# A change to a kernel

A Trainium2 kernel in raw Bass. Each change is traced through the code before it is run; then its result is given, and at the end why.

## The inputs

The reference program's inputs, by name, type and shape:

~~~text
L0_attn_a_x: float32 [4, 1024, 128]
L0_attn_a_Wk: float32 [128, 128]
L0_attn_a_Wq: float32 [128, 128]
L0_attn_a_Wv: float32 [128, 128]
L0_attn_a_Wo: float32 [128, 128]
L0_attn_a_bo: float32 [128]
L0_attn_a_kln_w: float32 [8]
L0_attn_a_kln_b: float32 [8]
L0_attn_a_qln_w: float32 [8]
L0_attn_a_qln_b: float32 [8]
L0_attn_b_ternary_factor_u: float32 [1024, 128]
L0_attn_b_ternary_factor_v: float32 [1024, 128]
L0_ffn_ln1_g: float32 [128]
L0_ffn_ln1_b: float32 [128]
L0_ffn_attn_w: float32 [128, 128]
L0_ffn_ln2_g: float32 [128]
L0_ffn_ln2_b: float32 [128]
L0_ffn_gate_w: float32 [8, 128]
L0_ffn_gate_proj: float32 [8, 512, 128]
L0_ffn_up_proj: float32 [8, 512, 128]
L0_ffn_down_proj: float32 [8, 128, 512]
~~~

## The kernel

This version passes the check below. Parts that the changes do not touch are left out, as marked.

~~~python
from contextlib import ExitStack
import concourse.bass as bass
from concourse import mybir
F32 = mybir.dt.float32
F32R = mybir.dt.float32r
BF16 = mybir.dt.bfloat16
U32 = mybir.dt.uint32
I32 = mybir.dt.int32
ALU = mybir.AluOpType
ACT = mybir.ActivationFunctionType
AX = mybir.AxisListType
P = 128
BATCH, SEQ, DIM = 4, 1024, 128
TILES = SEQ // P
ALL = BATCH * TILES
HALF = 512
EPS = 1e-5
HEADS, HD = 16, 8
GROUP = 4
GROUPS = HEADS // GROUP
STACK = P // GROUP
MASKED = -1e30
CH, RANK = 16, 64
MSG_SCALE = 0.03125
EXPERTS, INTER = 8, 512
BLOCKS = INTER // P
UNITS = EXPERTS * BLOCKS
GTOK = 4
TOP = 2
UNROLL = 8
HALVES = 2
FULL_NB = TOP * ALL // HALVES - (EXPERTS - 1)
HALF_NB = TOP * ALL // HALVES + EXPERTS - 1
NB = TOP * ALL + EXPERTS - 1
RING = 4
# ... lines 36 to 41 stand in the diff
    return bass.DynSlice(start, size)
class Link:
    def __init__(self, eng, sem, base=0):
        self.eng, self.sem, self.base, self.n = eng, sem, base, 0
    def __call__(self, ins):
        self.n += 1
        ins.then_inc(self.sem, 1)
        self.eng.wait_ge(self.sem, self.base + self.n)
def row_moments(dve, link, stats, mean, spread, work, tiles, spread_twice=None):
# ... lines 51 to 53 left out
    link(dve.scalar_tensor_tensor(out=work, in0=work, scalar=0.25, in1=work, op0=ALU.mult, op1=ALU.mult))
    link(dve.tensor_tensor(spread, stats[:, 0:tiles, 2], stats[:, 0:tiles, 5], ALU.add))
    link(dve.scalar_tensor_tensor(out=spread, in0=spread, scalar=1.0 / DIM, in1=work, op0=ALU.mult, op1=ALU.add))
# ... lines 57 to 61 left out
def half_columns(a):
    n = ALL // HALVES
    return slice(a * n, (a + 1) * n), slice(2 * a * n, (2 * a + 1) * n), slice((2 * a + 1) * n, (2 * a + 2) * n)
def half_moments(dve, link, k, a):
    mine, plain, twice = half_columns(a)
    return row_moments(dve, link, k["stats"][:, mine, :], k["x_mean"][:, mine], k["x_dev"][:, plain], k["x_work"][:, :],
                       ALL // HALVES, k["x_dev"][:, twice])
def half_deviations(act, k, a):
    _, plain, twice = half_columns(a)
    both = k["x_dev"][:, plain.start:twice.stop]
    return act.activation(both, both, ACT.Sqrt)
def half_scales(dve, link, k, a):
    mine, plain, twice = half_columns(a)
    both = slice(plain.start, twice.stop)
    link(dve.reciprocal(k["x_rstd"][:, both], k["x_dev"][:, both]))
    return dve.scalar_tensor_tensor(out=k["x_away"][:, mine], in0=k["x_mean"][:, mine], scalar=-1.0, in1=k["x_rstd"][:, twice],
                                    op0=ALU.mult, op1=ALU.mult)
# ... lines 79 to 81 left out
def clear_semaphores(nc, sems, drained=True):
    with nc.Block(no_gpsimd_drain=not drained) as block:
        @block.gpsimd
        def _(pool):
# ... lines 86 to 92 left out
def setup_phase(nc, d, k):
    with ExitStack() as ctx, ExitStack() as phase:
        def sb(name, shape, dt=F32):
            return ctx.enter_context(nc.sbuf_tensor(name, shape, dt))
        sems = []
        def sem(name):
            sems.append(ctx.enter_context(nc.semaphore(name)))
            return sems[-1]
        small_raw = sb("small_raw", [P, 2, DIM])
# ... lines 102 to 104 left out
        vec_rows = ctx.enter_context(nc.psum_tensor("vec_rows", [P, HALF], F32))
        small_turned = ctx.enter_context(nc.psum_tensor("small_turned", [P, HALF], F32))
        row_numbers = ctx.enter_context(nc.psum_tensor("row_numbers", [P, HALF], F32))
        x_in, attn_in, small_in, vec_in, col_in = (
            sem(n) for n in ("x_in", "attn_in", "small_in", "vec_in", "col_in"))
        ident_zero, ident_done, consts_done, ones_done, ident16_done, vec_full, small_full, copied = (
# ... lines 111 to 118 stand in the diff
            sp.dma_start(k["x"][:, 0:TILES * DIM].rearrange("p (n e) -> p n e", e=DIM),
                         d["x"][0].rearrange("(n p) e -> p n e", p=P)).then_inc(x_in, 16)
            for i, name in enumerate(("qln_w", "qln_b", "kln_w", "kln_b")):
# ... lines 122 to 124 left out
            for i, name in enumerate(("Wq", "Wk", "Wv")):
                sp.dma_start(k["w_qkv"][:, i * DIM:(i + 1) * DIM], d[name]).then_inc(attn_in, 16)
            sp.dma_start(k["w_o"][:, :], d["Wo"]).then_inc(attn_in, 16)
            sp.dma_start(small_raw[:, 0, :], d["attn_w"]).then_inc(small_in, 16)
            sp.dma_start(small_raw[0:EXPERTS, 1, :], d["gate_w"]).then_inc(small_in, 16)
            for i, name in enumerate(("ln1_g", "ln1_b", "ln2_g", "ln2_b")):
                sp.dma_start(k["ln_cols"][:, i:i + 1], d[name].rearrange("(p a) -> p a", a=1)).then_inc(col_in, 16)
            sp.wait_ge(x_in, 16)
            sp.wait_ge(attn_in, 64)
            sp.wait_ge(col_in, 64)
# ... lines 135 to 142 stand in the diff
            pool.memset(k["mask"][:, :], 0.0).then_inc(ident_zero, 1)
            pool.wait_ge(ident_zero, 2)
            pool.affine_select(out=k["ident"][:, :], in_=k["ident"][:, :], compare_op=ALU.not_equal, fill=1.0,
                               base=0, pattern=[[-1, P]], channel_multiplier=1).then_inc(ident_done, 1)
            pool.affine_select(out=k["mask"][:, :], in_=k["mask"][:, :], compare_op=ALU.is_ge, fill=MASKED,
                               base=0, pattern=[[-1, P]], channel_multiplier=1).then_inc(consts_done, 1)
            pool.memset(k["clear_rows"][:, :, :], 0.0).then_inc(clear_zero, 1)
            pool.memset(k["ones"][:, :], 1.0).then_inc(below_ones, 1)
            pool.memset(k["below"][:, :], 1.0).then_inc(below_ones, 1)
# ... lines 152 to 157 stand in the diff
            pool.memset(k["k_st"][:, :, :, 3 * HD:3 * HD + 2], 1.0)
        @block.vector
        def _(dve):
            dve.memset(ones_row[:, :], 1.0).then_inc(ones_done, 1)
            dve.wait_ge(ident_done, 1)
            dve.tensor_copy(k["ident16"][:, :], k["ident"][:, :]).then_inc(ident16_done, 1)
# ... lines 164 to 166 left out
            dve.memset(k["k_apart1"][:, :, :].bitcast(F32), 0.0).then_inc(other_zero, 1)
# ... lines 168 to 170 left out
            dve.tensor_copy(k["bo_rows"][:, :], vec_rows[:, 4 * HD:4 * HD + DIM]).then_inc(copied, 1)
            dve.wait_ge(attn_in, 64)
            by_head = k["w_qkv"][:, 0:2 * DIM].rearrange("p (h s) -> p h s", s=HD)
            dve.tensor_reduce(head_sums[:, :], by_head, AX.X, ALU.add).then_inc(centre, 1)
# ... lines 175 to 184 left out
            ins.then_inc(copied, 1)
        @block.tensor
        def _(pe):
# ... lines 188 to 192 left out
            pe.transpose(small_turned[:, 0:DIM], small_raw[:, 0, :], k["ident"][:, :])
            pe.transpose(small_turned[:, DIM:DIM + EXPERTS], small_raw[0:EXPERTS, 1, :],
                         k["ident"][0:EXPERTS, 0:EXPERTS]).then_inc(small_full, 1)
            pe.wait_ge(below_done, 1)
# ... lines 197 to 202 stand in the diff
    RINGS = 6
    HALVES_OF = 2
# ... lines 205 to 210 left out
    with ExitStack() as ctx, ExitStack() as phase:
        def sb(name, shape, dt=F32):
            return ctx.enter_context(nc.sbuf_tensor(name, shape, dt))
        sems = []
        def sem(name):
            sems.append(ctx.enter_context(nc.semaphore(name)))
            return sems[-1]
# ... lines 218 to 240 left out
        o_acc = ctx.enter_context(nc.psum_tensor("a_o_acc", [P, SEQ], F32))
        x_in, rows_clear, link_sem, var_ready, dev_ready, z_ready, stack_ready, shift_ready = (
# ... lines 243 to 272 left out
        SCORES, MAXES = list(score_units()), list(max_units())
# ... lines 274 to 744 left out
        def _(dve):
# ... lines 746 to 823 left out
            def normalise(u, link, g, n):
                src = u.next()
                u.wait_full(dve)
                mine = slice(n * HALF_T, (n + 1) * HALF_T)
                o = src[:, :].rearrange("p (t h s) -> p t h s", t=HALF_T, s=STACK)
                link(dve.reciprocal(o_den[:, mine, :], o[:, :, :, HD]))
                dve.tensor_tensor(o_tok[:, mine, g * GROUP:(g + 1) * GROUP, :], o[:, :, :, 0:HD],
                                  o_den[:, mine, :].unsqueeze(3).broadcast_to([P, HALF_T, GROUP, HD]), ALU.mult).then_inc(u.free(), 1)
# ... lines 832 to 902 left out
            before = link.n
# ... lines 904 to 923 left out
def moe_phase(nc, d, k, name, first_time, out_dram=None):
    GROUPS_ALL = ALL // GTOK
    HALF_GROUPS = GROUPS_ALL // HALVES
    COLS = GTOK * DIM
    DOWNS = EXPERTS
    CHUNKS = 3 * EXPERTS
    RAWS = 12
    FACTOR_PARTS = CH * DIM // HALF
    HALF_TILES = ALL // HALVES
# ... lines 933 to 938 stand in the diff
    with ExitStack() as ctx, ExitStack() as phase:
        def sb(n, shape, dt=F32):
            return ctx.enter_context(nc.sbuf_tensor(f"{name}_{n}", shape, dt))
        sems = []
        def sem(n):
            sems.append(ctx.enter_context(nc.semaphore(f"{name}_{n}")))
            return sems[-1]
        def pair(n):
            return [ctx.enter_context(nc.psum_tensor(f"{name}_{n}{i}", [P, HALF], F32)) for i in range(2)]
# ... lines 948 to 954 stand in the diff
        rank = sb("rank", [P, EXPERTS])
        blocks_int = sb("blocks_int", [P, EXPERTS], U32)
        parts, reach0, reach1 = (sb(n, [P, 2, EXPERTS]) for n in ("parts", "reach0", "reach1"))
        rest, open_rows, jump = (sb(n, [P, EXPERTS]) for n in ("rest", "open_rows", "jump"))
        firsts = sb("firsts", [P, ZONES, EXPERTS])
# ... lines 960 to 981 left out
        norm, normT = inner, silu
        gate, up, out = pair("gate"), pair("up"), pair("out")
        inner_turn = out
        t_turn, y_ps = (ctx.enter_context(nc.psum_tensor(f"{name}_{n}", [P, HALF], F32)) for n in ("t_turn", "y_ps"))
        tally = [t_turn, y_ps]
        raw_in = [sem(f"raw_in{i}") for i in range(RAWS)]
        weight_full, weight_hi, weight_free, down_taken = (
# ... lines 989 to 995 stand in the diff
        chosen_ready, counts_full, places_ready, table_ready, x_summed = (
            sem(n) for n in ("chosen_ready", "counts_full", "places_ready", "table_ready", "x_summed"))
# ... lines 998 to 1007 left out
        landed = [sem(f"landed{g}") for g in range(GROUPS_ALL)]
# ... lines 1009 to 1013 left out
        PIECE = UNITS * P // PIECES
# ... lines 1015 to 1017 left out
        factor_bank = gate + up
        factors = k["uv"][:, :].rearrange("p (c z) -> p c z", z=DIM)
        block = phase.enter_context(nc.Block(no_gpsimd_drain=first_time))
        def chunk(c):
            if c < DOWNS:
# ... lines 1023 to 1037 stand in the diff
        def _(sp):
            if not first_time:
                for i, w in enumerate(prepared):
                    for n in range(PIECES):
                        cols = slice(n * PIECE, (n + 1) * PIECE)
                        sp.dma_start(w[:, cols].bitcast(F32), k["weights"][i][:, cols].bitcast(F32)).then_inc(weights_in, 16)
            for c in range(CHUNKS if first_time else 0):
                e, mat, _ = chunk(c)
# ... lines 1046 to 1055 left out
            def keep_weights(piece):
                i, n = divmod(piece, KEPT)
                cols = slice(n * HALF, (n + 1) * HALF)
# ... lines 1059 to 1061 left out
            def bring_back(a):
# ... lines 1063 to 1065 left out
                rows = back_rows[0:DUMP, :].rearrange("(t p n) e -> p t n e", p=P, n=TOP)
                for g in range(HALF_GROUPS):
                    at = a * HALF_TILES + g * GTOK
# ... lines 1069 to 1094 left out
            def store(g):
                rows = out_dram.rearrange("b (n p) e -> p (b n) e", p=P)
                x = k["x"][:, :].rearrange("p (n e) -> p n e", e=DIM)
                sp.wait_ge(token_done, GTOK * (g + 1))
                sp.dma_start(rows[:, g * GTOK:(g + 1) * GTOK, :], x[:, g * GTOK:(g + 1) * GTOK, :]).then_inc(out_stored, 16)
# ... lines 1100 to 1102 left out
            if out_dram is not None:
# ... lines 1104 to 1106 left out
                sp.wait_ge(out_stored, 16 * GROUPS_ALL)
        @block.tensor
        def _(pe):
            def turn_weight(c):
                pe.wait_ge(raw_in[c % RAWS], 16 * (c // RAWS + 1))
                if c >= DOWNS + 2:
                    pe.wait_ge(weight_free, c - 1 - DOWNS)
                elif c >= 2:
                    pe.wait_ge(down_taken, c - 1)
# ... lines 1116 to 1150 stand in the diff
                flat = chosen[:, tiles(a), :].rearrange("p t e -> p (t e)")
# ... lines 1152 to 1159 stand in the diff
            count(0)
# ... lines 1161 to 1168 stand in the diff
                pe.wait_ge(down_taken, DOWNS)
                pe.wait_ge(factors_scaled, 1)
                for i in range(FACTOR_PARTS):
                    for j in range(HALF // DIM):
                        at = i * HALF + j * DIM
                        mm = pe.transpose(factor_bank[i][:, j * P:(j + 1) * P], k["uv"][:, at:at + DIM], k["ident"][:, :])
                    mm.then_inc(factors_turned, 1)
# ... lines 1176 to 1179 left out
            def turn_rows(b):
                pe.wait_ge(loaded[b % UNROLL], 16 * (b // UNROLL + 1))
                pe.transpose(t_turn[:, 0:P], t_rows[b % UNROLL][:, 0:DIM], k["ident"][:, :]).then_inc(t_turned, 1)
            def products(to, w, e, i):
                cols = ds(e * INTER, INTER)
# ... lines 1185 to 1187 left out
            def turn_inner(b):
# ... lines 1189 to 1192 left out
                for ib in range(BLOCKS):
                    mm = pe.transpose(inner_turn[p][:, ib * P:(ib + 1) * P], inner[p][:, ib * P:(ib + 1) * P], k["ident"][:, :])
                mm.then_inc(inner_turned, 1)
            def down(b, e):
# ... lines 1197 to 1200 left out
                for ib in range(BLOCKS):
                    mm = pe.matmul(y_ps[:, 0:DIM], innerT[p][:, ib * P:(ib + 1) * P], w_down[:, ds(e * INTER + ib * DIM, DIM)],
# ... lines 1203 to 1208 left out
            for b in range(NB):
# ... lines 1210 to 1220 left out
                products(gate[p], 0, e, p).then_inc(gate_full, 1)
                if b >= 2:
                    pe.wait_ge(inner_ready[p], b // 2)
                products(up[p], 1, e, p).then_inc(up_full, 1)
# ... lines 1225 to 1231 left out
        def _(act):
            def normalise(g):
# ... lines 1234 to 1252 stand in the diff
                if mat == 2:
# ... lines 1254 to 1289 stand in the diff
                for i in range(FACTOR_PARTS):
                    act.wait_ge(factors_turned, i + 1)
                    act.copy(k["uvT"][:, i * HALF:(i + 1) * HALF], factor_bank[i][:, :]).then_inc(factors_kept, 1)
            act.wait_ge(gap_ready, 1)
            act.activation(ratio[:, :], second[:, :], ACT.Exp).then_inc(ratio_ready, 1)
            def high_rows(b):
# ... lines 1296 to 1298 left out
                act.copy(t_hi[b % 2][:, :], t32[b % 2][:, :]).then_inc(t_hi_ready, 1)
            def copy_turned(b):
# ... lines 1301 to 1304 left out
                act.copy(innerT[p][:, :], inner_turn[p][:, :]).then_inc(innerT_ready[p], 1)
            high_rows(0)
            for b in range(NB):
# ... lines 1308 to 1313 left out
                act.activation(silu[p][:, :], gate[p][:, :], ACT.Silu).then_inc(silu_ready[p], 1)
# ... lines 1315 to 1317 left out
            if first_time:
                act.wait_ge(var_ready, 4)
                act.activation(k["x_dev"][:, tiles(0)], k["x_dev"][:, tiles(0)], ACT.Sqrt).then_inc(dev_ready, 1)
        @block.gpsimd
        def _(pool):
            def by_tile(tiles_of_x, g):
                return tiles_of_x[:, g * COLS:(g + 1) * COLS].rearrange("p (t e) -> p t e", e=DIM)
            def over_row(column):
                return column.unsqueeze(2).broadcast_to([P, GTOK, DIM])
            def centre(g):
# ... lines 1328 to 1337 stand in the diff
                t, n = a * HALF_TILES + j // TOP, j % TOP
                pool.indirect_dma_start(sent_rows[:, :], bass.IndirectOffsetOnAxis(ap=row_of[:, n, t:t + 1], axis=0),
                                        norm_all[:, t, :], None).then_inc(sent[a], 16)
            def scatter(n):
                pool.wait_ge(y_ready, n + 1)
# ... lines 1343 to 1351 stand in the diff
                scatter(n)
                if LEAD + n < SENT:
                    send(1, LEAD + n)
# ... lines 1355 to 1361 stand in the diff
        def _(dve):
            link = Link(dve, link_sem)
            for e in range(EXPERTS):
                ins = dve.memset(rank[:, e:e + 1], float(EXPERTS - e))
            link(ins)
            flat_stats = k["stats"][:, :, :].rearrange("p t s -> p (t s)")
            def stats_of(src, at):
                return dve.bn_stats(flat_stats[:, ds(at * 6, 6)], src[:, ds(at * DIM, DIM)])
            def group_stats(src, g):
                for t in range(GTOK):
                    ins = stats_of(src, g * GTOK + t)
                return ins
            def weight_low(c):
# ... lines 1375 to 1428 stand in the diff
                link(dve.tensor_reduce(top, values, AX.X, ALU.max))
                link(dve.tensor_tensor(dst, values, over_experts(top), ALU.is_equal))
                ranks = rank[:, :].unsqueeze(1).broadcast_to([P, HALF_TILES, EXPERTS])
                link(dve.tensor_tensor(dst, dst, ranks, ALU.mult))
                link(dve.tensor_reduce(at, dst, AX.X, ALU.max))
                link(dve.tensor_tensor(dst, dst, over_experts(at), ALU.is_equal))
            def route(a):
                mine = tiles(a)
                values, ours, others = logits[:, mine, :], pick[:, mine, :], other[:, mine, :]
# ... lines 1438 to 1499 left out
                numbers = tally[a][:, 2 * FLAT:2 * FLAT + NB].unsqueeze(2).broadcast_to(bounds)
                starts = firsts[:, :, :].rearrange("p n e -> p (n e)").unsqueeze(1).broadcast_to(bounds)
                link(dve.tensor_tensor(at_block[:, :, :], numbers, starts, ALU.is_ge))
                link(dve.tensor_reduce(expert_sum[:, :], at_block[:, :, :], AX.X, ALU.add))
                for _ in range(ZONES - 1):
                    link(dve.tensor_scalar(zone[:, :], expert_sum[:, :], float(EXPERTS), -float(EXPERTS), ALU.is_gt, ALU.mult))
# ... lines 1506 to 1516 stand in the diff
            dve.wait_ge(ratio_ready, 1)
            link(dve.tensor_scalar(share[:, :], ratio[:, :], 1.0, None, ALU.add))
            link(dve.reciprocal(share[:, :], share[:, :]))
            link(dve.tensor_tensor(ratio[:, :], ratio[:, :], share[:, :], ALU.mult))
            def rows_in(b):
# ... lines 1522 to 1525 left out
                dve.tensor_scalar(t32[p][:, :], t_turn[:, 0:P], k["ln_cols"][:, 2:3], k["ln_cols"][:, 3:4],
                                  ALU.mult, ALU.add).then_inc(t32_ready, 1)
                dve.scalar_tensor_tensor(out=goes_to[slot][:, :], in0=t_rows[slot][:, DIM + 1:DIM + 2], scalar=code_of[:, b:b + 1],
                                         in1=t_rows[slot][:, DIM:DIM + 1], op0=ALU.not_equal, op1=ALU.add).then_inc(goes_ready, 1)
                dve.wait_ge(t_hi_ready, b + 1)
                dve.tensor_tensor(t_lo[p][:, :], t32[p][:, :], t_hi[p][:, :].bitcast(F32), ALU.subtract).then_inc(t_lo_ready, 1)
# ... lines 1532 to 1579 left out
                dve.reciprocal(k["x_rstd"][:, tiles(0)], k["x_dev"][:, tiles(0)])
# ... lines 1581 to 1588 left out
def message_phase(nc, k):
    PAIRS = TILES // 2
    SIDE = TILES // 2
    MOVES = 16
    CHANNELS = BATCH * CH
    LATE = ALL // HALVES
    GROUPS_LATE = (ALL - LATE) // GTOK
    ADDING = {(0, 0): 0, (0, 1): 1, (0, CH - 1): 2, (1, 0): 3}
    with ExitStack() as ctx, ExitStack() as phase:
        def sb(n, shape, dt=F32):
            return ctx.enter_context(nc.sbuf_tensor(f"m_{n}", shape, dt))
        sems = []
        def sem(n):
            sems.append(ctx.enter_context(nc.semaphore(f"m_{n}")))
            return sems[-1]
        def ps(n, width):
            return ctx.enter_context(nc.psum_tensor(f"m_{n}", [P, width], F32))
# ... lines 1606 to 1625 left out
        link_sem, var_ready, dev_ready, z_ready, z_full, zT_high, zT_ready = (
            sem(n) for n in ("link", "var_ready", "dev_ready", "z_ready", "z_full", "zT_high", "zT_ready"))
# ... lines 1628 to 1901 left out
                pool.tensor_tensor(fin_hi[:, :, :], fin_w[:, :, :], k["ones"][:, :].unsqueeze(1).broadcast_to([P, 2, DIM]), ALU.mult).then_inc(fin_high, 1)
# ... lines 1903 to 1914 left out
        def _(dve):
# ... lines 1916 to 1940 left out
            def normalise(b):
                if b == BATCH // HALVES:
                    scale(1)
                if b:
                    dve.wait_ge(z_full, 2 * b)
                means, rstds = (k["x_mean"], k["x_rstd"]) if b < BATCH // HALVES else (mean, rstd)
                for t in range(TILES):
                    n = b * TILES + t
                    ins = dve.tensor_scalar(z[:, t, :], k["x"][:, n * DIM:(n + 1) * DIM], means[:, n:n + 1], rstds[:, n:n + 1],
                                            ALU.subtract, ALU.mult)
                    if t % 4 == 3:
                        ins.then_inc(z_ready, 1)
# ... lines 1953 to 1973 left out
            def empty_sources(n, g):
                dve.wait_ge(v1_high, 2 * n + g + 1)
                cols = slice(g * 2 * P, (g + 1) * 2 * P)
# ... lines 1977 to 2049 left out
def hybrid_kernel(nc, d, out):
    def allocate(ctx, k, shapes):
        for name, (shape, dt) in shapes.items():
# ... lines 2053 to 2058 left out
    with ExitStack() as whole:
        for name in ("f1", "f2"):
            k["sent", name] = [whole.enter_context(nc.semaphore(f"{name}_sent{i}")) for i in range(HALVES)]
            k["scattered", name] = [whole.enter_context(nc.semaphore(f"{name}_scattered{i}")) for i in range(RING)]
# ... lines 2063 to 2069 stand in the diff
        with ExitStack() as attention:
            allocate(attention, k, {"ident16": ([P, P], BF16), "mask": ([P, P], BF16),
                                    "w_qkv": ([P, 3 * DIM], F32), "w_o": ([P, DIM], F32),
# ... lines 2073 to 2105 left out
~~~

## The check

Each version is built for the chip and then run in the instruction-level simulator with its race detector on. The run must end, and the outputs must be finite and agree with the reference within bounds. A version can fail by a data race, a semaphore race, a deadlock, NaN or inf, wrong values, a read of memory that it has not written, or a refusal by the build. The simulator fills memory that was never written with NaN and refuses most reads of bytes that still belong to an earlier tile.

## Change 1, to the kernel above

~~~diff
--- before.py
+++ after.py
@@ -36,6 +36,7 @@
 ROW = DIM + 2
 DUMP = TOP * ALL * P
 CLEARED = range(0, NB, RING)
+HEAD_COLS = DIM + 2 * EXPERTS
 def scattered_by(blocks, i):
     return 16 * len(range(i, blocks, RING))
 def ds(start, size):
@@ -111,8 +112,16 @@
             sem(n) for n in ("ident_zero", "ident_done", "consts_done", "ones_done", "ident16_done", "vec_full", "small_full", "copied"))
         below_ones, below_done, clear_zero, rows_counted, row_doubled = (
             sem(n) for n in ("below_ones", "below_done", "clear_zero", "rows_counted", "row_doubled"))
-        centre, apart_zero, other_zero = (sem(n) for n in ("centre", "apart_zero", "other_zero"))
+        centre, apart_zero, other_zero, plain_zero = (sem(n) for n in ("centre", "apart_zero", "other_zero", "plain_zero"))
         head_sums = sb("head_sums", [P, 2 * HEADS])
+        centring, folding, constant_row = (sb(n, [P, P]) for n in ("centring", "folding", "constant_row"))
+        plain_w, gained_w = (sb(n, [P, HEAD_COLS]) for n in ("plain_w", "gained_w"))
+        gate_parts = sb("gate_parts", [P, 2, EXPERTS])
+        gate_ps, weight_ps = (ctx.enter_context(nc.psum_tensor(n, [P, HALF], F32)) for n in ("gate_ps", "weight_ps"))
+        centring_part, centring_done, folding_done, row_zero, row_done = (
+            sem(n) for n in ("centring_part", "centring_done", "folding_done", "row_zero", "row_done"))
+        plain_done, parts_done, gates_full, gates_done, folded_full, folded_done, gained_done, weights_full = (
+            sem(n) for n in ("plain_done", "parts_done", "gates_full", "gates_done", "folded_full", "folded_done", "gained_done", "weights_full"))
         block = phase.enter_context(nc.Block())
         @block.sync
         def _(sp):
@@ -135,8 +144,24 @@
         @block.scalar
         def _(act):
             act.wait_ge(small_full, 1)
-            act.copy(k["attn_wT"][:, :], small_turned[:, 0:DIM])
-            act.copy(k["gate_wT"][:, :], small_turned[:, DIM:DIM + EXPERTS]).then_inc(copied, 1)
+            act.wait_ge(col_in, 64)
+            act.wait_ge(plain_zero, 1)
+            gains, biases = (k["ln_cols"][:, i:i + 1] for i in (2, 3))
+            for i, column in enumerate((gains, biases)):
+                ins = act.activation(gate_parts[:, i, :], small_turned[:, DIM:DIM + EXPERTS], ACT.Identity, scale=column)
+            ins.then_inc(parts_done, 1)
+            act.copy(plain_w[:, 0:DIM], small_turned[:, 0:DIM])
+            act.wait_ge(row_zero, 1)
+            act.copy(constant_row[:, P - 1:P], k["ln_cols"][:, 1:2]).then_inc(row_done, 1)
+            act.wait_ge(gates_full, 1)
+            act.copy(gained_w[:, DIM + EXPERTS:], gate_ps[:, 0:EXPERTS]).then_inc(gates_done, 1)
+            act.copy(k["gate_bias"][:, :], gate_ps[:, EXPERTS:2 * EXPERTS])
+            act.wait_ge(folded_full, 1)
+            act.copy(plain_w[:, DIM:DIM + EXPERTS], gate_ps[:, 2 * EXPERTS:3 * EXPERTS]).then_inc(folded_done, 1)
+            act.wait_ge(folded_done, 1)
+            act.activation(gained_w[:, 0:DIM + EXPERTS], plain_w[:, 0:DIM + EXPERTS], ACT.Identity, scale=k["ln_cols"][:, 0:1]).then_inc(gained_done, 1)
+            act.wait_ge(weights_full, 1)
+            act.copy(k["head_w"][:, :], weight_ps[:, 0:HEAD_COLS]).then_inc(copied, 1)
         @block.gpsimd
         def _(pool):
             pool.memset(k["ident"][:, :], 0.0).then_inc(ident_zero, 1)
@@ -152,6 +177,15 @@
             pool.wait_ge(below_ones, 2)
             pool.affine_select(out=k["below"][:, :], in_=k["below"][:, :], compare_op=ALU.is_ge, fill=0.0,
                                base=-1, pattern=[[1, P]], channel_multiplier=-1).then_inc(below_done, 1)
+            pool.memset(plain_w[:, DIM + EXPERTS:], 0.0).then_inc(plain_zero, 1)
+            pool.memset(constant_row[:, :], 0.0).then_inc(row_zero, 1)
+            pool.tensor_scalar(centring[:, :], k["ones"][:, :], -1.0 / DIM, None, ALU.mult).then_inc(centring_part, 1)
+            pool.wait_ge(centring_part, 1)
+            pool.tensor_tensor(centring[:, :], centring[:, :], k["ident"][:, :], ALU.add).then_inc(centring_done, 1)
+            pool.affine_select(out=folding[:, :], in_=k["ident"][:, :], compare_op=ALU.not_equal, fill=-1.0,
+                               base=-(P - 1), pattern=[[0, P]], channel_multiplier=1).then_inc(centring_part, 1)
+            pool.wait_ge(centring_part, 2)
+            pool.memset(folding[:, P - 1:P], 0.0).then_inc(folding_done, 1)
             pool.memset(k["k_apart0"][:, :, :].bitcast(F32), 0.0)
             pool.memset(k["k_st"][:, :, :, :], 0.0).then_inc(apart_zero, 1)
             pool.wait_ge(apart_zero, 1)
@@ -197,6 +231,17 @@
             pe.matmul(row_numbers[:, 0:1], k["below"][:, :], k["ones"][:, 0:1], start=True, stop=True)
             pe.matmul(row_numbers[:, 1:1 + ALL], k["ones"][:, :], k["below"][:, 0:ALL],
                       start=True, stop=True).then_inc(rows_counted, 1)
+            pe.wait_ge(centring_done, 1)
+            pe.wait_ge(parts_done, 1)
+            pe.matmul(gate_ps[:, 0:EXPERTS], centring[:, :], gate_parts[:, 0, :], start=True, stop=True)
+            pe.matmul(gate_ps[:, EXPERTS:2 * EXPERTS], k["ones"][:, :], gate_parts[:, 1, :], start=True, stop=True).then_inc(gates_full, 1)
+            pe.wait_ge(gates_done, 1)
+            pe.matmul(gate_ps[:, 2 * EXPERTS:3 * EXPERTS], small_raw[:, 0, :], gained_w[:, DIM + EXPERTS:], start=True, stop=True).then_inc(folded_full, 1)
+            pe.wait_ge(folding_done, 1)
+            pe.wait_ge(row_done, 1)
+            pe.wait_ge(gained_done, 1)
+            pe.matmul(weight_ps[:, 0:HEAD_COLS], folding[:, :], gained_w[:, :], start=True, stop=False)
+            pe.matmul(weight_ps[:, 0:HEAD_COLS], constant_row[:, :], plain_w[:, :], start=False, stop=True).then_inc(weights_full, 1)
         phase.close()
         clear_semaphores(nc, sems)
 def attention_phase(nc, d, k):
@@ -933,6 +978,7 @@
     FLAT = HALF_TILES * EXPERTS
     SENT = TOP * HALF_TILES
     LEAD = 14
+    PAIRS = GTOK // 2
     SUM_PARTS = 2 * GROUPS_ALL
     SUMS_FROM, BACK_AFTER, ADDS_FROM, ADDS_PAIR = 18, HALF_NB + 12, HALF_NB + 7, 3
     ZONES = 3
@@ -948,7 +994,8 @@
         LAST = ALL - TILES
         mean2, work2, spread2, dev2, rstd2 = (sb(n, [P, HALF_TILES]) for n in ("mean2", "work2", "spread2", "dev2", "rstd2"))
         h = sb("h", [P, ALL * DIM])
-        y_away = sb("y_away", [P, HALF_TILES])
+        away2, slope = (sb(n, [P, HALF_TILES]) for n in ("away2", "slope"))
+        raw_logits = sb("raw_logits", [P, ALL, 2 * EXPERTS])
         norm_all = sb("norm_all", [P, ALL, ROW])
         logits, pick, other, chosen = (sb(n, [P, ALL, EXPERTS]) for n in ("logits", "pick", "other", "chosen"))
         count0, count1, place = (sb(n, [P, HALF_TILES, EXPERTS]) for n in ("count0", "count1", "place"))
@@ -989,7 +1036,7 @@
             sem(n) for n in ("weight_full", "weight_hi", "weight_free", "down_taken"))
         link_sem, stats_done, var_ready, dev_ready, scale_ready = (
             sem(n) for n in ("link", "stats_done", "var_ready", "dev_ready", "scale_ready"))
-        last_stats, y_part, late_y_done = (sem(n) for n in ("last_stats", "y_part", "late_y_done"))
+        last_stats, y_part, added, second_scaled = (sem(n) for n in ("last_stats", "y_part", "added", "second_scaled"))
         y_done, norm_ready, turn_full, normT_ready, product_full, product_free = (
             sem(n) for n in ("y_done", "norm_ready", "turn_full", "normT_ready", "product_full", "product_free"))
         norm_kept, gap_ready, ratio_ready = (sem(n) for n in ("norm_kept", "gap_ready", "ratio_ready"))
@@ -1023,15 +1070,15 @@
                 return c, 2, slice(c * INTER, (c + 1) * INTER)
             e, mat = divmod(c - DOWNS, 2)
             return e, mat, slice(e * INTER, (e + 1) * INTER)
-        def beside(a, turn_no, g):
+        def beside(a, i):
             if not (a and first_time):
                 return range(0)
-            at = DOWNS + 2 * (turn_no * HALF_GROUPS + g)
-            return range(at, at + 2)
+            at = DOWNS + 4 * i
+            return range(at, at + 4)
         def groups(a):
             return range(a * HALF_GROUPS, (a + 1) * HALF_GROUPS)
-        def step_of(a, turn_no, g):
-            return (2 * a + turn_no) * HALF_GROUPS + g - a * HALF_GROUPS
+        def pair_tiles(g, j):
+            return slice(g * GTOK + 2 * j, g * GTOK + 2 * j + 2)
         def tiles(a):
             return slice(a * HALF_TILES, (a + 1) * HALF_TILES)
         @block.sync
@@ -1116,35 +1163,29 @@
                 for j in range(BLOCKS):
                     mm = pe.transpose(out[c % 2][:, j * P:(j + 1) * P], raw[c % RAWS][:, j * P:(j + 1) * P], k["ident"][:, :])
                 mm.then_inc(weight_full, 1)
-            def head(a, turn_no):
-                w = k[("attn_wT", "gate_wT")[turn_no]]
-                cols = w.shape[1]
+            def head(a):
                 def turn_group(g):
-                    q = step_of(a, turn_no, g)
-                    if turn_no:
-                        pe.wait_ge(norm_kept, g + 1)
-                    else:
-                        pe.wait_ge(norm_ready, g + 1)
-                    if q >= 2:
-                        pe.wait_ge(normT_ready, q - 1)
+                    pe.wait_ge(norm_ready, g + 1)
+                    if g >= 2:
+                        pe.wait_ge(normT_ready, g - 1)
                     for t in range(GTOK):
-                        src = norm_all[:, g * GTOK + t, 0:DIM] if turn_no else norm[g % 2][:, t * DIM:(t + 1) * DIM]
-                        mm = pe.transpose(gate[g % 2][:, t * P:(t + 1) * P], src, k["ident"][:, :])
+                        mm = pe.transpose(gate[g % 2][:, t * P:(t + 1) * P], norm[g % 2][:, t * DIM:(t + 1) * DIM], k["ident"][:, :])
                     mm.then_inc(turn_full, 1)
                 mine = groups(a)
                 turn_group(mine[0])
                 for i, g in enumerate(mine):
                     if g + 1 in mine:
                         turn_group(g + 1)
-                    q = step_of(a, turn_no, g)
-                    pe.wait_ge(normT_ready, q + 1)
-                    if q >= 2:
-                        pe.wait_ge(product_free, q - 1)
-                    for t in range(GTOK):
-                        mm = pe.matmul(up[g % 2][:, t * cols:(t + 1) * cols], normT[g % 2][:, t * P:(t + 1) * P], w[:, :],
-                                       start=True, stop=True)
-                    mm.then_inc(product_full, 1)
-                    for c in beside(a, turn_no, i):
+                    pe.wait_ge(normT_ready, g + 1)
+                    for j in range(PAIRS):
+                        if g:
+                            pe.wait_ge(product_free, PAIRS * (g - 1) + j + 1)
+                        for t in range(2):
+                            at = (2 * j + t) * P
+                            mm = pe.matmul(up[j][:, t * HEAD_COLS:(t + 1) * HEAD_COLS], normT[g % 2][:, at:at + P], k["head_w"][:, :],
+                                           start=True, stop=True)
+                        mm.then_inc(product_full, 1)
+                    for c in beside(a, i):
                         turn_weight(c)
             def count(a):
                 pe.wait_ge(chosen_ready, a + 1)
@@ -1152,8 +1193,7 @@
                 pe.matmul(tally[a][:, 0:FLAT], k["below"][:, :], flat, start=True, stop=True)
                 pe.matmul(tally[a][:, FLAT:2 * FLAT], k["ones"][:, :], flat, start=True, stop=True)
                 pe.matmul(tally[a][:, 2 * FLAT:2 * FLAT + P], k["ones"][:, :], k["below"][:, :], start=True, stop=True).then_inc(counts_full, 1)
-            head(0, 0)
-            head(0, 1)
+            head(0)
             if first_time:
                 for c in range(DOWNS // 2):
                     turn_weight(c)
@@ -1161,8 +1201,7 @@
             if first_time:
                 for c in range(DOWNS // 2, DOWNS):
                     turn_weight(c)
-            head(1, 0)
-            head(1, 1)
+            head(1)
             count(1)
             if first_time:
                 pe.wait_ge(weight_free, CHUNKS - DOWNS)
@@ -1234,19 +1273,20 @@
                 a = g // HALF_GROUPS
                 twice = half_columns(a)[2].start - a * HALF_TILES
                 if g >= 2:
-                    before = g - 2
-                    act.wait_ge(turn_full, step_of(before // HALF_GROUPS, 0, before) + 1)
+                    act.wait_ge(turn_full, g - 1)
                 for t in range(GTOK):
                     at = g * GTOK + t
                     ins = act.activation(norm[g % 2][:, t * DIM:(t + 1) * DIM], k["x"][:, at * DIM:(at + 1) * DIM], ACT.Identity,
                                          bias=k["x_away"][:, at:at + 1], scale=k["x_rstd"][:, twice + at:twice + at + 1])
                 ins.then_inc(norm_ready, 1)
-            def plain_rows(g):
-                plain = half_columns(1)[1].start - HALF_TILES
-                for t in range(g * GTOK, (g + 1) * GTOK):
-                    ins = act.activation(h[:, t * DIM:(t + 1) * DIM], k["x"][:, t * DIM:(t + 1) * DIM], ACT.Identity,
-                                         bias=y_away[:, t - HALF_TILES:t - HALF_TILES + 1], scale=k["x_rstd"][:, plain + t:plain + t + 1])
-                ins.then_inc(late_y_done, 1)
+            def keep_rows(a):
+                act.wait_ge(second_scaled, a + 1)
+                for g in groups(a):
+                    for t in range(GTOK):
+                        at, mine = g * GTOK + t, g * GTOK + t - a * HALF_TILES
+                        ins = act.activation(norm_all[:, at, 0:DIM], h[:, at * DIM:(at + 1) * DIM], ACT.Identity,
+                                             bias=away2[:, mine:mine + 1], scale=rstd2[:, mine:mine + 1])
+                    ins.then_inc(norm_kept, 1)
             def weight_high(c):
                 _, mat, cols = chunk(c)
                 act.wait_ge(weight_full, c + 1)
@@ -1254,36 +1294,32 @@
                     act.copy(w_down[:, cols], out[c % 2][:, :]).then_inc(down_taken, 1)
                 else:
                     act.copy(w_hi[mat][:, cols], out[c % 2][:, :]).then_inc(weight_hi, 1)
-            def head(a, turn_no):
-                if turn_no:
-                    act.wait_ge(var_ready, 1 + 2 * a)
-                    act.activation(dev2[:, :], spread2[:, :], ACT.Sqrt).then_inc(dev_ready, 1)
+            def head(a):
                 mine = groups(a)
-                if not turn_no:
-                    if a:
-                        act.wait_ge(scale_ready, 1)
-                    for g in mine[:2]:
-                        normalise(g)
+                if a:
+                    act.wait_ge(scale_ready, 1)
+                for g in mine[:2]:
+                    normalise(g)
                 for i, g in enumerate(mine):
-                    act.wait_ge(turn_full, step_of(a, turn_no, g) + 1)
-                    act.activation(normT[g % 2][:, :], gate[g % 2][:, :], ACT.Identity, bias=k["ln_cols"][:, 2 * turn_no + 1:2 * turn_no + 2],
-                                   scale=k["ln_cols"][:, 2 * turn_no:2 * turn_no + 1]).then_inc(normT_ready, 1)
-                    if not turn_no and g + 2 in mine:
+                    act.wait_ge(turn_full, g + 1)
+                    act.activation(normT[g % 2][:, :], gate[g % 2][:, :], ACT.Identity, bias=k["ident"][:, P - 1:P],
+                                   scale=k["below"][:, P - 1:P]).then_inc(normT_ready, 1)
+                    if g + 2 in mine:
                         normalise(g + 2)
-                    if not turn_no and a:
-                        plain_rows(g)
-                    if turn_no and not a and i == 1:
-                        act.wait_ge(var_ready, 2)
+                    if not a and not i:
+                        act.wait_ge(var_ready, 1)
                         half_deviations(act, k, 1).then_inc(dev_ready, 1)
-                    for c in beside(a, turn_no, i):
+                    for c in beside(a, i):
                         weight_high(c)
-            head(0, 0)
-            head(0, 1)
+                act.wait_ge(var_ready, 2 + a)
+                act.activation(dev2[:, :], spread2[:, :], ACT.Sqrt).then_inc(dev_ready, 1)
+            head(0)
+            keep_rows(0)
             if first_time:
                 for c in range(DOWNS):
                     weight_high(c)
-            head(1, 0)
-            head(1, 1)
+            head(1)
+            keep_rows(1)
             if first_time:
                 act.wait_ge(factors_in, 32)
                 act.activation(k["uv"][:, :], k["uv"][:, :], ACT.Identity, scale=MSG_SCALE).then_inc(factors_scaled, 1)
@@ -1328,10 +1364,13 @@
                 mine = slice(g * GTOK, (g + 1) * GTOK)
                 pool.tensor_tensor(by_tile(h, g), by_tile(k["x"], g), over_row(k["x_mean"][:, mine]), ALU.subtract).then_inc(y_part, 1)
             centre(0)
-            for g in range(HALF_GROUPS):
-                if g + 1 < HALF_GROUPS:
+            for g in range(GROUPS_ALL):
+                if g + 1 == HALF_GROUPS:
+                    pool.wait_ge(scale_ready, 1)
+                if g + 1 < GROUPS_ALL:
                     centre(g + 1)
-                plain = half_columns(0)[1].start + g * GTOK
+                a = g // HALF_GROUPS
+                plain = half_columns(a)[1].start + (g - a * HALF_GROUPS) * GTOK
                 pool.wait_ge(y_part, g + 1)
                 pool.tensor_tensor(by_tile(h, g), by_tile(h, g), over_row(k["x_rstd"][:, plain:plain + GTOK]), ALU.mult).then_inc(y_done, 1)
             def send(a, j):
@@ -1343,9 +1382,11 @@
                 pool.indirect_dma_start(back_rows[:, :], bass.IndirectOffsetOnAxis(ap=goes_to[n % UNROLL][:, :], axis=0),
                                         y_rows[n % RING][:, :], None).then_inc(scattered[n % RING], 16)
             pool.wait_ge(places_ready, 1)
+            pool.wait_ge(norm_kept, HALF_GROUPS)
             for j in range(SENT):
                 send(0, j)
             pool.wait_ge(places_ready, HALVES)
+            pool.wait_ge(norm_kept, GROUPS_ALL)
             for j in range(LEAD):
                 send(1, j)
             for n in range(NB):
@@ -1355,7 +1396,7 @@
                 part = n - SUMS_FROM
                 if 0 <= part < SUM_PARTS:
                     if not part:
-                        pool.wait_ge(product_free, step_of(1, 0, GROUPS_ALL - 1) + 1)
+                        pool.wait_ge(added, PAIRS * GROUPS_ALL)
                     cols = slice(part * ALL * DIM // SUM_PARTS, (part + 1) * ALL * DIM // SUM_PARTS)
                     pool.tensor_tensor(k["x"][:, cols], k["x"][:, cols], h[:, cols], ALU.add).then_inc(x_summed, 1)
         @block.vector
@@ -1375,54 +1416,50 @@
                 e, mat, cols = chunk(c)
                 dve.wait_ge(weight_hi, c - DOWNS + 1)
                 dve.tensor_tensor(w_lo[mat][:, cols], out[c % 2][:, :], w_hi[mat][:, cols].bitcast(F32), ALU.subtract).then_inc(weight_free, 1)
-            def first_head(a):
+            def head(a):
                 for i, g in enumerate(groups(a)):
-                    q = step_of(a, 0, g)
-                    dve.wait_ge(product_full, q + 1)
-                    if a:
-                        dve.wait_ge(late_y_done, i + 1)
-                    else:
-                        dve.wait_ge(y_done, g + 1)
-                    mine = h[:, g * COLS:(g + 1) * COLS]
-                    dve.tensor_tensor(mine, mine, up[g % 2][:, :], ALU.add).then_inc(product_free, 1)
+                    dve.wait_ge(y_done, g + 1)
+                    for j in range(PAIRS):
+                        mine = pair_tiles(g, j)
+                        dve.wait_ge(product_full, PAIRS * g + j + 1)
+                        rows = h[:, mine.start * DIM:mine.stop * DIM].rearrange("p (t e) -> p t e", e=DIM)
+                        product = up[j][:, 0:2 * HEAD_COLS].rearrange("p (t e) -> p t e", e=HEAD_COLS)
+                        dve.tensor_tensor(rows, rows, product[:, :, 0:DIM], ALU.add).then_inc(added, 1)
+                        dve.tensor_copy(raw_logits[:, mine, :], product[:, :, DIM:]).then_inc(product_free, 1)
                     if i:
-                        dve.wait_ge(product_free, q)
+                        dve.wait_ge(added, PAIRS * g)
                         group_stats(h, g - 1).then_inc(stats_done, 1)
-                    for c in beside(a, 0, i):
+                    for c in beside(a, i):
                         weight_low(c)
-                dve.wait_ge(product_free, q + 1)
+                    if not a and i == 1:
+                        late_scales()
+                dve.wait_ge(added, PAIRS * (g + 1))
                 group_stats(h, g).then_inc(stats_done, 1)
                 dve.wait_ge(stats_done, HALF_GROUPS * (a + 1))
                 row_moments(dve, link, k["stats"][:, tiles(a), :], mean2[:, :], spread2[:, :], work2[:, :], HALF_TILES).then_inc(var_ready, 1)
-                dve.wait_ge(dev_ready, 1 + 2 * a)
+                values, (_, plain, twice) = logits[:, tiles(a), :], half_columns(a)
+                link(dve.tensor_tensor(slope[:, :], k["x_rstd"][:, plain], k["x_dev"][:, twice], ALU.mult))
+                dve.wait_ge(product_free, PAIRS * (g + 1))
+                link(dve.tensor_tensor(values, raw_logits[:, tiles(a), EXPERTS:], over_experts(slope[:, :]), ALU.mult))
+                link(dve.tensor_tensor(values, values, raw_logits[:, tiles(a), 0:EXPERTS], ALU.add))
+                dve.wait_ge(dev_ready, 2 + a)
+                if a:
+                    dve.wait_ge(norm_kept, HALF_GROUPS)
                 link(dve.reciprocal(rstd2[:, :], dev2[:, :]))
-            flat_logits = logits[:, :, :].rearrange("p t e -> p (t e)")
-            def second_head(a):
-                for i, g in enumerate(groups(a)):
-                    for t in range(GTOK):
-                        at, mine = g * GTOK + t, i * GTOK + t
-                        ins = dve.tensor_scalar(norm_all[:, at, 0:DIM], h[:, at * DIM:(at + 1) * DIM], mean2[:, mine:mine + 1],
-                                                rstd2[:, mine:mine + 1], ALU.subtract, ALU.mult)
-                    ins.then_inc(norm_kept, 1)
-                if not a:
-                    for t in range(LAST, ALL):
-                        ins = stats_of(k["x"], t)
-                    ins.then_inc(last_stats, 1)
-                    dve.wait_ge(last_stats, 1)
-                    half_moments(dve, link, k, 1).then_inc(var_ready, 1)
-                for i, g in enumerate(groups(a)):
-                    if not a and i == 2:
-                        dve.wait_ge(dev_ready, 2)
-                        link(half_scales(dve, link, k, 1))
-                        mine, plain, _ = half_columns(1)
-                        dve.scalar_tensor_tensor(out=y_away[:, :], in0=k["x_mean"][:, mine], scalar=-1.0, in1=k["x_rstd"][:, plain],
-                                                 op0=ALU.mult, op1=ALU.mult).then_inc(scale_ready, 1)
-                    dve.wait_ge(product_full, step_of(a, 1, g) + 1)
-                    dve.tensor_copy(flat_logits[:, g * GTOK * EXPERTS:(g + 1) * GTOK * EXPERTS],
-                                    up[g % 2][:, 0:GTOK * EXPERTS]).then_inc(product_free, 1)
-                    for c in beside(a, 1, i):
-                        weight_low(c)
-                dve.wait_ge(product_free, step_of(a, 1, g) + 1)
+                dve.scalar_tensor_tensor(out=away2[:, :], in0=mean2[:, :], scalar=-1.0, in1=rstd2[:, :],
+                                         op0=ALU.mult, op1=ALU.mult).then_inc(second_scaled, 1)
+                link(dve.tensor_tensor(values, values, over_experts(rstd2[:, :]), ALU.mult))
+                biases = k["gate_bias"][:, :].unsqueeze(1).broadcast_to([P, HALF_TILES, EXPERTS])
+                link(dve.tensor_tensor(values, values, biases, ALU.add))
+            def late_moments():
+                for t in range(LAST, ALL):
+                    ins = stats_of(k["x"], t)
+                ins.then_inc(last_stats, 1)
+                dve.wait_ge(last_stats, 1)
+                half_moments(dve, link, k, 1).then_inc(var_ready, 1)
+            def late_scales():
+                dve.wait_ge(dev_ready, 1)
+                half_scales(dve, link, k, 1).then_inc(scale_ready, 1)
             def over_experts(column):
                 return column.unsqueeze(2).broadcast_to([P, HALF_TILES, EXPERTS])
             def pick_first(dst, values, top, at):
@@ -1506,11 +1543,11 @@
                     link(dve.tensor_tensor(expert_sum[:, :], expert_sum[:, :], zone[:, :], ALU.add))
                 dve.tensor_scalar(code_of[:, :], expert_sum[:, :], -1.0, float(EXPERTS + 1), ALU.mult, ALU.add)
                 dve.tensor_scalar(expert_of[:, :], expert_sum[0:1, :], -1.0, None, ALU.add).then_inc(table_ready, 1)
+            late_moments()
             for a in range(HALVES):
                 dve.tensor_copy(norm_all[:, tiles(a), DIM], k["sent_to"][:, tiles(a)])
             for a in range(HALVES):
-                first_head(a)
-                second_head(a)
+                head(a)
                 route(a)
             dve.tensor_tensor(second[:, :], second[:, :], best[:, :], ALU.subtract).then_inc(gap_ready, 1)
             dve.wait_ge(table_ready, 1)
@@ -2063,7 +2100,7 @@
         allocate(whole, k, {"x": ([P, ALL * DIM], F32),
                             "stats": ([P, ALL, 6], F32),
                             "ident": ([P, P], F32), "ln_cols": ([P, 4], F32),
-                            "attn_wT": ([P, DIM], F32), "gate_wT": ([P, EXPERTS], F32),
+                            "head_w": ([P, HEAD_COLS], F32), "gate_bias": ([P, EXPERTS], F32),
                             "x_mean": ([P, ALL], F32), "x_away": ([P, ALL], F32), "x_work": ([P, ALL // HALVES], F32),
                             "x_dev": ([P, 2 * ALL], F32), "x_rstd": ([P, 2 * ALL], F32),
                             "below": ([P, P], F32), "ones": ([P, P], F32), "sent_to": ([P, ALL], F32)})
~~~

### Trace

1. Hunks in order.
- Constants: `HEAD_COLS = DIM + 2 * EXPERTS` = 144.
- Setup allocations: SBUF `centring`, `folding`, `constant_row`, `plain_w`, `gained_w`, `gate_parts`; PSUM `gate_ps` and `weight_ps`, each [P, 512] fp32, one 2 KiB bank; 14 semaphores.
- Setup ACT, Pool and PE: weights folded into `k["head_w"]` [P, 144] and `k["gate_bias"]` [P, 8].
- `moe_phase` allocations: `y_away` out; `away2`, `slope`, `raw_logits` in; `PAIRS` = 2; semaphores `added`, `second_scaled`.
- `beside`, `pair_tiles`; PE `head(a)`: one turn per half, product into `up[j]`.
- ACT `head`, `keep_rows`; Pool centring over all 8 groups and `norm_kept` waits.
- DVE `head`, `late_moments`, `late_scales`; `allocate` names.

2. Does the Pool code in setup order its own reads? `centring` reads `ones` and `ident`. The wait `below_ones, 2` is met by memsets behind the `ident` select in Pool's program; `ones` itself is one of them. `centring_part` orders the remaining rewrites: 1 before the add, 2 before `folding[:, P - 1:P]`. The zeroed tail of `plain_w` increments `plain_zero`, and `constant_row` increments `row_zero`; ACT waits on both. All operands are SBUF, legal for Pool.

3. Is every byte of the folded weights written before a read? `gained_w` columns 136:144 come from `gate_ps`, columns 0:136 from `plain_w`. `plain_w` has 0:128 from the ACT copy, 128:136 from `folded_full`, and 136:144 zero. The ACT copy of 0:128 has no increment, but it precedes the copy whose `folded_done` ACT waits for; the Trainium skill's PSUM page calls ScalarE's queue strict FIFO. PE waits `folding_done`, `row_done`, `gained_done`. Closed.

4. Is the algebra right? `folding` is the identity with row 127 set to -1 and column 127 zero, so rows 0..126 of `head_w` are `gained_w[m] - gained_w[127]`, and row 127 is the bias row from `constant_row`. `below[:, P - 1]` is 1 for p < 127 and 0 at 127; `ident[:, P - 1]` is 1 only at 127. Thus normT row 127 is 1, and since normalised columns sum to zero the fold holds. The logit is `raw[:, 0:8] + raw[:, 8:16] * slope`, times `rstd2`, plus `gate_bias`; slope = `x_rstd[plain] * x_dev[twice]` turns the doubly normalised row into the plain one. The centred gate removes mean2. Values close.

5. Trace `gate_ps`. PE writes columns 0:8 and 8:16, then `gates_full`. ACT:
`act.copy(gained_w[:, DIM + EXPERTS:], gate_ps[:, 0:EXPERTS]).then_inc(gates_done, 1)`
`act.copy(k["gate_bias"][:, :], gate_ps[:, EXPERTS:2 * EXPERTS])`
PE: `pe.wait_ge(gates_done, 1)`, then the matmul into `gate_ps[:, 2 * EXPERTS:3 * EXPERTS]`, start=True.
Is the second copy ordered before that matmul? `gates_done` reaches 1 when the first copy completes, while the second is only queued. The second copy increments nothing, and its next neighbour on ACT is a wait on `folded_full`, which the matmul itself raises. So PE may write while ACT reads.
The bytes differ: 32..63 against 64..95 of each partition. The bank does not: `gate_ps` is one 2 KiB bank, and both accesses cover all four quadrants. The Trainium skill's PSUM page states that TensorE writing and ScalarE reading one bank and quadrant at once collide even at disjoint columns, and asks for semaphores by bank. No other line separates them: PE's `folding_done`, `row_done` and `gained_done` come after this matmul. This is an unordered bank conflict.

6. `weight_ps`: two matmuls, start then accumulate, read after `weights_full`. Nothing else touches that bank. `small_turned` is read by ACT after `small_full`; later PE writes go to `row_numbers`, `gate_ps` and `weight_ps`. Closed.

7. PE/ACT turn loop. g=0: `norm_ready` 1, no other wait, `turn_full` 1. g=2: waits `normT_ready` 1, so `gate[0]` has been read. g=7: waits 6. ACT `normalise(g)` waits `turn_full, g - 1`, the turn of g-2. `normT[g % 2]` is rewritten after `turn_full, g + 1`; the product of g-2 precedes that turn on PE, where matmuls complete in program order. Closed.

8. Products: `up[j]` spans 2 * 144 = 288 columns, inside a bank. g=1, j=0 waits `product_free` 1; g=1, j=1 waits 2; g=7, j=1 waits 14. DVE puts `product_free` on the second of its two reads, so here the whole bank is released properly.

9. Deviations and deadlock. `late_moments` gives `var_ready` 1; ACT at group 0 answers with `dev_ready` 1; DVE at i=1 runs `late_scales`, giving `scale_ready` 1. Pool waits for that only at g=3, after y_done 3, and DVE needs only 2 by then. `head(0)` ends with `var_ready` 2 and `dev_ready` 2; `head(1)` with 3 and 3. The later `act.wait_ge(var_ready, 4)` still leaves one increment for the closing code, whose lines are left out. No cycle appears.

10. `keep_rows(0)` reads `rstd2` and `away2`; in a=1 DVE waits `norm_kept, 4` before rewriting either. `mean2` may be rewritten sooner, but ACT does not read it. Pool's sends wait `norm_kept` 4 and 8. The sum into `x` waits `added` = 16, which implies every normalise has read `x`.

11. Weights: `beside(1, i)` gives 8+4i to 11+4i, i=0..3, ending at 23 = `CHUNKS` - 1. From c = 10 on, `turn_weight(c)` waits `weight_free, c - 9`, met by `weight_low(c - 2)`. ACT prepares g+2 before its weight copies, so PE is not starved. New space is about 2 KiB, mostly `raw_logits`; the total cannot be formed.

12. The main phase closes and values hold. The one fault found is in setup: the `gate_bias` copy against the third `gate_ps` matmul, unordered in one PSUM bank. It is met before any later phase. The bytes are disjoint, so it fails only through the bank rule; the expected report is a data race of the PSUM-bank kind.

Verdict before the run: it fails with a data race (chance of passing: 30 in 100).

### Result

The version failed with a data race.

~~~text
PsumBankConflict: PSUM bank conflict (core 0): PE WRITE(gate_ps) and the earlier Activation READ(gate_ps) both use PSUM bank 3, partitions 0-31, and nothing orders them: the earlier instruction is Activation instruction #6 and engine PE is only synchronized with Activation instructions through #5.
Prior Instruction I-83 : ACT TensorCopy out=[dt.float32@gate_bias_set:[[8, 128], [1, 8]]] in=[dt.float32@gate_ps_set+8:[[512, 128], [1, 8]]] 
Current Instruction I-163 :  PE Matmult wait:S[gates_done]>=1 out=[dt.float32@gate_ps_set+16:[[512, 128], [1, 8]]] in=[dt.float32@gained_w_set+136:[[144, 128], [1, 8]], dt.float32@small_raw_set:[[256, 128], [1, 128]]] start_tensor_calc=True stop_tensor_calc=True tile_size=(128, 128) tile_position=(0, 0)  update:S[folded_full]++1
~~~

## Trying a fix

Step 5 of the trace found this fault: ACT instruction #6, the `gate_bias` copy, reads `gate_ps`, while `gates_done` sits on #5, so the matmul into columns 16 to 23 of bank 3 is unordered against it. The increment has to come from the last reader.

~~~diff
--- before.py
+++ after.py
@@ -155,6 +155,6 @@
             act.copy(constant_row[:, P - 1:P], k["ln_cols"][:, 1:2]).then_inc(row_done, 1)
             act.wait_ge(gates_full, 1)
-            act.copy(gained_w[:, DIM + EXPERTS:], gate_ps[:, 0:EXPERTS]).then_inc(gates_done, 1)
-            act.copy(k["gate_bias"][:, :], gate_ps[:, EXPERTS:2 * EXPERTS])
+            act.copy(gained_w[:, DIM + EXPERTS:], gate_ps[:, 0:EXPERTS])
+            act.copy(k["gate_bias"][:, :], gate_ps[:, EXPERTS:2 * EXPERTS]).then_inc(gates_done, 1)
             act.wait_ge(folded_full, 1)
             act.copy(plain_w[:, DIM:DIM + EXPERTS], gate_ps[:, 2 * EXPERTS:3 * EXPERTS]).then_inc(folded_done, 1)
~~~

PE now starts the third `gate_ps` matmul only after the `gate_bias` copy, and the strict ACT queue puts the `gained_w` copy before that too. The count stays at 1, no space is added, and neither copy waits for PE again, so no cycle arises. The remaining risk is a second fault that this one hid: setup fails first, so nothing of `moe_phase` has run in the simulator yet, and lines left out there could matter. Chance of passing: 77 in 100.

The patched version passed the check.

The run confirms that the patched version builds, ends and agrees with the reference in the simulator; it was not run on a chip. The patch cures the fault: the increment now comes from the last read of `gate_ps` before PE writes there again, and ACT's queue order covers the first read. It gives up the overlap of the `gate_bias` copy with the third matmul. By the same rule, placing the third product in another PSUM bank that nothing else is using at that time would also remove the conflict.

## Why change 1 failed

The rule that decides is by bank and quadrant, not by address: the Trainium skill's PSUM page asks for PSUM to be guarded by semaphores that way, and the check applies it. Before the change ACT's two setup copies read only `small_turned`, and no printed PE line wrote that bank after `small_full`. Reusing `gate_ps` brought in the later write.

A run on a chip would be harmed if the two accesses overlap in time: the same page reports an error and mostly wrong data for colliding readers, disjoint columns included. Here wrong data could reach `gate_bias`.

The trace in hindsight. The trace's forecast was right. Step 5 decided it and holds: it named both copies, the matmul and the bank. Step 11's "about 2 KiB" of new space holds for `moe_phase` only: setup's new SBUF tensors add 2,752 bytes per partition while that phase runs (three of 512, two of 576 and one of 64). The patched version keeps all the other changed lines, so its pass settles the doubts there about deadlock, the weight folding and the deviation order, for the simulator only. Step 9 left the closing `var_ready` increment to left-out lines, and step 11 could not form the space total.

To carry over. When one engine's accesses to a PSUM bank are followed by another engine's access to the same bank and quadrant, even at other columns, check that the later engine's wait covers all of them. Where the first engine works in order, an increment on its last such access, or on a later engine instruction, is enough; one on the first access is not.
